# Layer norm, selective state-space scan, and routed low-rank gated output

A Trainium2 kernel in raw Bass, and a series of changes to it. Each change is traced through the code, then its result is given.

The kernel first layer-normalises 16 token tiles, transposes them into `xn_d`, and scales the low-rank features `z_t` by routing weights that are computed once for all tokens. It then walks `slots()`, where each slot overlaps the projection and convolution of chunk `cx`, the scan of chunk `cs` and the output product of chunk `co`. The sync engine moves data, the tensor engine multiplies into PSUM, the scalar engine applies activations, the vector engine runs the convolution and the scan, and GpSimd multiplies `hb` by `cb`. Every block of 128 channels is member `j` of a pair `i`, and `pairs` issues the first and last pair separately around a `Fori`. Semaphores with cumulative counts order the engines, and `Seq` counts marked instructions so that an engine can wait for its own earlier ones.

## The inputs

The reference program's inputs, by name, type and shape:

~~~text
L0_attn_hidden_states: float32 [2, 1024, 1024]
L0_attn_W_in: float32 [4096, 1024]
L0_attn_conv_w: float32 [2048, 4]
L0_attn_conv_b: float32 [2048]
L0_attn_W_x: float32 [96, 2048]
L0_attn_W_dt: float32 [2048, 64]
L0_attn_b_dt: float32 [2048]
L0_attn_A_log: float32 [2048, 16]
L0_attn_D: float32 [2048]
L0_attn_W_out: float32 [1024, 2048]
L0_ffn_W: float32 [1024, 1024]
L0_ffn_b: float32 [1024]
L0_ffn_A: float32 [1024, 32]
L0_ffn_Bmat: float32 [32, 1024]
L0_ffn_LiMEs: float32 [8, 32]
~~~

## The kernel

This version passes the check below.

~~~python
from contextlib import ExitStack
import concourse.bass as bass
from concourse import mybir
F32 = mybir.dt.float32
ALU = mybir.AluOpType
ACT = mybir.ActivationFunctionType
AX = mybir.AxisListType
P = 128
BATCH, L, H = 2, 1024, 1024
D_IN, N, K_CONV, R = 2048, 16, 4, 64
E, RANK = 8, 32
TOK = BATCH * L
T = 512
NC = TOK // T
HALVES = L // T
KH = H // P
MT = D_IN // P
OT = H // P
SS = R + 2 * N
TT = TOK // P
NA = P // 2
U = 2
NU = N // U
PAIRS = MT // 2
WX = KH * P
WXX = WX + SS
WXW = WXX + K_CONV + 1
SP_A, SP_B, SP_D, SP_W = 0, N, N + 1, N + 2
SPW = SP_W + P
FW = KH * P + P + 1
HALO = K_CONV - 1
class Seq:
    def __init__(self, eng, sem):
        self.eng, self.sem, self.base, self.turn, self.n = eng, sem, 0, 0, 0
    def start(self, per, turn):
        self.per, self.turn, self.n = per, turn, 0
    def end(self, turns):
        assert self.n == self.per, (self.n, self.per)
        self.base += self.per * turns
    def did(self, ins):
        ins.then_inc(self.sem, 1)
        self.n += 1
    def wait(self):
        self.eng.wait_ge(self.sem, self.turn * self.per + (self.base + self.n))
def build(nc, x, xt, w_in, w_s, w_g, w_o, w_f, w8, a_r, lime, lime_t, b8, ident, blk, out):
    ctx = ExitStack()
    with ctx:
        sb = lambda name, shape: ctx.enter_context(nc.sbuf_tensor(name, shape, F32))
        sem = lambda name: ctx.enter_context(nc.semaphore(name))
        dram = lambda name, shape: nc.dram_tensor(name, shape, F32, kind="Internal").ap()
        xn_d = dram("xn_d", (TT, P, KH, P))
        zp_d = dram("zp_d", (NC, RANK, T))
        u_d = dram("u_d", (NC, MT, P, T))
        sg_d = dram("sg_d", (NC, MT, P, T))
        g_d = dram("g_d", (NC, OT, P, T))
        y_d = dram("y_d", (NC, MT, P, T))
        bc_d = dram("bc_d", (NC, 2, N * T))
        idt = sb("idt", [P, P])
        blkt = sb("blkt", [SS, SS])
        eps = sb("eps", [P, 3])
        bb = sb("bb", [P, N, T])
        cb = sb("cb", [P, N, T])
        hb = sb("hb", [P, 2, U, T])
        da = sb("da", [P, 2, U, T])
        yb = sb("yb", [P, MT, T])
        xn = sb("xn", [P, KH, T])
        zp = sb("zp", [RANK, T])
        wx = sb("wx", [P, 2, WXW])
        wg = sb("wg", [P, 2, WX])
        wf = sb("wf", [P, FW])
        wo = sb("wo", [P, MT * P])
        ws = sb("ws", [P, 2, SPW])
        xraw = sb("xraw", [P, T + HALO])
        tails = sb("tails", [P, MT, HALO])
        xc = sb("xc", [P, T])
        uo = sb("uo", [P, 2, T])
        sgo = sb("sgo", [P, T])
        fo = sb("fo", [P, T])
        ui = sb("ui", [P, 2, T])
        sgi = sb("sgi", [P, 2, T])
        rl = sb("rl", [P, T])
        lg = sb("lg", [P, T])
        ndt = sb("ndt", [P, T])
        dtu = sb("dtu", [P, T])
        aex = sb("aex", [P, 2, N])
        st = sb("st", [P, N])
        states = sb("states", [P, MT, N])
        yacc = sb("yacc", [P, T])
        yo = sb("yo", [P, T])
        xo = sb("xo", [P, T])
        go = sb("go", [P, T])
        ssr = sb("ssr", [SS, T])
        ssn = sb("ssn", [SS, T])
        ps = [ctx.enter_context(nc.psum_tensor(f"ps{k}", [P, T], F32)) for k in range(8)]
        p_x, p_g, p_dt, p_ss, p_o, p_f, p_ms, _ = ps
        flat = lambda t: t[:].rearrange("p a b -> p (a b)")
        lnx = [bb[:, 2 * j:2 * j + 2, :].rearrange("p a b -> p (a b)") for j in range(2)]
        lnn = [bb[:, 4 + 2 * j:6 + 2 * j, :].rearrange("p a b -> p (a b)") for j in range(2)]
        lnt = [bb[:, 8 + 2 * j:10 + 2 * j, :].rearrange("p a b -> p (a b)").rearrange("p (k t) -> p k t", k=KH) for j in range(2)]
        z_t = cb[0:RANK, 0:TOK // T, :].rearrange("p a b -> p (a b)")
        w8t = cb[:, 4, 0:KH * E].rearrange("p (k e) -> p k e", k=KH)
        art = cb[:, 5, 0:KH * RANK].rearrange("p (k e) -> p k e", k=KH)
        limet = cb[0:E, 6, 0:RANK]
        limett = cb[0:RANK, 6, RANK:RANK + E]
        b8t = cb[0:NA, 7, 0:E]
        w_t = cb[0:E, 8:10, :].rearrange("p a b -> p (a b)")
        rt = lambda k: cb[0:NA, 10 + k // 4, (k % 4) * TT * E:(k % 4 + 1) * TT * E].rearrange("p (a b) -> p a b", a=TT)
        small = cb[:, 14, :]
        st6 = small[:, 0:24].rearrange("p (j a b) -> p j a b", j=2, a=2)
        mv = small[:, 24:28].rearrange("p (j a) -> p j a", j=2)
        std = small[:, 28:32]
        gmx = small[0:NA, 40:48]
        r16 = lambda k: small[0:NA, 64 + 16 * k:80 + 16 * k]
        s_const, s_eps = sem("s_const"), sem("s_eps")
        ln_in = [sem("ln_in0"), sem("ln_in1")]
        ln_var, ln_std, ln_norm = sem("ln_var"), sem("ln_std"), sem("ln_norm")
        ln_tr, ln_tc, ln_zh = sem("ln_tr"), sem("ln_tc"), sem("ln_zh")
        ln_z, ln_h, ln_st = sem("ln_z"), sem("ln_h"), sem("ln_st")
        r_pe, r_act, r_dve, r_pool, r_zp = sem("r_pe"), sem("r_act"), sem("r_dve"), sem("r_pool"), sem("r_zp")
        ld_x = [sem("ld_x0"), sem("ld_x1")]
        ld_g = [sem("ld_g0"), sem("ld_g1")]
        ld_s = [sem("ld_s0"), sem("ld_s1")]
        ld_f, ld_o, ld_xn, ld_y, ld_b, ld_c = (sem(n) for n in ("ld_f", "ld_o", "ld_xn", "ld_y", "ld_b", "ld_c"))
        st_u, st_sg, st_g, st_y, st_o, st_bc = (sem(n) for n in ("st_u", "st_sg", "st_g", "st_y", "st_o", "st_bc"))
        pe_x, act_x, dve_conv, act_u, pe_ss = (sem(n) for n in ("pe_x", "act_x", "dve_conv", "act_u", "pe_ss"))
        pe_g, act_sg, pe_f, act_f = (sem(n) for n in ("pe_g", "act_sg", "pe_f", "act_f"))
        act_ss, pe_ms, act_rms, dve_ssn = (sem(n) for n in ("act_ss", "pe_ms", "act_rms", "dve_ssn"))
        pe_dt, act_sp, dve_dt, act_da, dve_h, pool_p, dve_y = (
            sem(n) for n in ("pe_dt", "act_sp", "dve_dt", "act_da", "dve_h", "pool_p", "dve_y"))
        pe_o, dve_o = sem("pe_o"), sem("dve_o")
        sp_passed, dve_passed = sem("sp_passed"), sem("dve_passed")
        act_seq, dve_seq = sem("act_seq"), sem("dve_seq")
        block = ctx.enter_context(nc.Block())
        def slots():
            for s in range(NC + 2):
                chunk = lambda c: c if 0 <= c < NC else None
                yield chunk(s), chunk(s - 1), chunk(s - 2)
        def pairs(eng, body):
            body(0, True, False, 1)
            with eng.Fori(1, PAIRS - 1) as i:
                body(i, False, False, PAIRS - 2)
            body(PAIRS - 1, False, True, 1)
        @block.sync
        def _(sp):
            def wait(s, count):
                sp.wait_ge(s, count)
                if not isinstance(count, int):
                    sp.sem_inc(sp_passed, 1)
            for dst, src in ((idt[:], ident), (blkt[:], blk), (w8t, w8), (art, a_r), (limet, lime),
                             (limett, lime_t), (b8t, b8)):
                sp.dma_start(dst, src).then_inc(s_const, 16)
            def ln_load(t, j, pair):
                sp.dma_start(lnx[j], x[t]).then_inc(ln_in[j], 16)
            ln_load(0, 0, 0)
            ln_load(1, 1, 0)
            def ln_pair(i):
                for j in range(2):
                    t = i * 2 + j
                    wait(ln_norm, t + 1)
                    wait(ln_tc, t + 1)
                    sp.dma_start(xn_d[t], lnt[j]).then_inc(ln_st, 16)
                    nxt = t + 2
                    sp.dma_start(lnx[j], x[nxt]).then_inc(ln_in[j], 16)
            ln_pair(0)
            with sp.Fori(1, TT // 2) as i:
                ln_pair(i)
            wait(ln_in[0], 16 * (TT // 2 + 1))
            wait(ln_in[1], 16 * (TT // 2 + 1))
            wait(ln_st, 16 * TT)
            wait(r_zp, 1)
            for c in range(NC):
                sp.dma_start(zp_d[c], z_t[:, c * T:(c + 1) * T]).then_inc(ln_st, 16)
            wait(ln_st, 16 * (TT + NC))
            def load_x(c, m, j, gx):
                sp.dma_start(wx[:, j, :], w_in[m]).then_inc(ld_x[j], 16)
                sp.dma_start(wg[:, j, :], w_g[m]).then_inc(ld_g[j], 16)
            def load_s(c, m, j):
                sp.dma_start(ws[:, j, :], w_s[m]).then_inc(ld_s[j], 16)
                sp.dma_start(ui[:, j, :], u_d[c, m]).then_inc(ld_s[j], 16)
                sp.dma_start(sgi[:, j, :], sg_d[c, m]).then_inc(ld_s[j], 16)
            for cx, cs, co in slots():
                if cx is not None:
                    if cx > 0:
                        wait(pe_g, MT * cx)
                        wait(pe_f, OT * cx)
                        wait(pe_ss, MT * cx)
                        wait(dve_conv, MT * cx)
                        wait(act_f, OT * cx)
                    load_x(cx, 0, 0, MT * cx)
                    sp.dma_start(wf[:], w_f[0]).then_inc(ld_f, 16)
                    for r in range(T // P):
                        sp.dma_start(xn[:, :, r * P:(r + 1) * P], xn_d[cx * (T // P) + r]).then_inc(ld_xn, 16)
                    sp.dma_start(zp[:], zp_d[cx]).then_inc(ld_xn, 16)
                if cs is not None:
                    wait(st_u, 16 * MT * (cs + 1))
                    wait(st_sg, 16 * MT * (cs + 1))
                    if cs > 0:
                        wait(dve_y, MT * cs)
                    load_s(cs, 0, 0)
                    wait(dve_ssn, cs + 1)
                    sp.dma_start(bc_d[cs].rearrange("a (n t) -> (a n) t", n=N), ssn[R:SS, :]).then_inc(st_bc, 16)
                    wait(st_bc, 16 * (cs + 1))
                    if cs > 0:
                        wait(pool_p, NU * MT * cs)
                    for h4 in range(2):
                        w = N * T // 2
                        sp.dma_start(flat(bb)[:, h4 * w:(h4 + 1) * w],
                                     bc_d[cs, 0:1, h4 * w:(h4 + 1) * w].partition_broadcast(P)).then_inc(ld_b, 16)
                        sp.dma_start(flat(cb)[:, h4 * w:(h4 + 1) * w],
                                     bc_d[cs, 1:2, h4 * w:(h4 + 1) * w].partition_broadcast(P)).then_inc(ld_c, 16)
                if co is not None:
                    wait(st_y, 16 * MT * (co + 1))
                    wait(st_g, 16 * OT * (co + 1))
                    if co > 0:
                        wait(pe_o, OT * co)
                    sp.dma_start(yb[:], y_d[co].rearrange("m p t -> p m t")).then_inc(ld_y, 16)
                def body(i, first, last, turns, cx=cx, cs=cs, co=co):
                    for j in range(2):
                        m = i * 2 + j
                        if not (last and j == 1):
                            nj = 1 - j
                            if cs is not None:
                                gs = m + MT * cs
                                if cs > 0 or not (first and j == 0):
                                    wait(dve_y, gs)
                                load_s(cs, m + 1, nj)
                            if cx is not None:
                                gx = m + MT * cx
                                if cx > 0 or not (first and j == 0):
                                    wait(pe_ss, gx)
                                    wait(pe_g, gx)
                                    wait(dve_conv, gx)
                                load_x(cx, m + 1, nj, gx + 1)
                        if cx is not None:
                            gx = m + MT * cx
                            wait(act_u, gx + 1)
                            sp.dma_start(u_d[cx, m], uo[:, j, :]).then_inc(st_u, 16)
                            wait(act_sg, gx + 1)
                            sp.dma_start(sg_d[cx, m], sgo[:]).then_inc(st_sg, 16)
                            if j == 0:
                                gf = i + OT * cx
                                wait(act_f, gf + 1)
                                sp.dma_start(g_d[cx, i], fo[:]).then_inc(st_g, 16)
                                if not last:
                                    sp.dma_start(wf[:], w_f[i + 1]).then_inc(ld_f, 16)
                        if co is not None:
                            go_n = i + OT * co
                            if j == 0:
                                if co > 0 or not first:
                                    wait(pe_o, go_n)
                                    wait(dve_o, go_n)
                                    wait(st_o, 16 * go_n)
                                sp.dma_start(wo[:], w_o[i]).then_inc(ld_o, 16)
                                sp.dma_start(xo[:], xt[co, i]).then_inc(ld_o, 16)
                                sp.dma_start(go[:], g_d[co, i]).then_inc(ld_o, 16)
                            else:
                                wait(dve_o, go_n + 1)
                                sp.dma_start(out[co, i], xo[:]).then_inc(st_o, 16)
                        if cs is not None:
                            gs = m + MT * cs
                            wait(dve_y, gs + 1)
                            sp.dma_start(y_d[cs, m], yo[:]).then_inc(st_y, 16)
                pairs(sp, body)
            sp.wait_ge(st_o, 16 * OT * NC)
        @block.tensor
        def _(pe):
            mm = nc.tensor.matmul
            pe.wait_ge(s_const, 16 * 7)
            def ln_pair(i):
                for j in range(2):
                    t = i * 2 + j
                    pe.wait_ge(ln_norm, t + 1)
                    for k in range(KH):
                        ins = nc.tensor.transpose(ps[2 * j + k // 4][:, (k % 4) * P:(k % 4 + 1) * P],
                                                  lnn[j][:, k * P:(k + 1) * P], idt[:])
                    ins.then_inc(ln_tr, 1)
                    pe.wait_ge(ln_tc, t + 1)
                    if not (isinstance(i, int) and j == 0):
                        pe.wait_ge(ln_z, t)
                        pe.wait_ge(ln_h, t)
                    for k in range(KH):
                        mm(ps[4][0:RANK, 0:P], art[:, k, :], lnt[j][:, k, :], start=(k == 0), stop=(k == KH - 1))
                    for k in range(KH):
                        ins = mm(ps[5][0:NA, 0:E], lnt[j][:, k, 1:P:2], w8t[:, k, :], start=(k == 0), stop=(k == KH - 1))
                    ins.then_inc(ln_zh, 1)
            ln_pair(0)
            with pe.Fori(1, TT // 2) as i:
                ln_pair(i)
            pe.wait_ge(ln_z, TT)
            for t in range(TT):
                ins = mm(ps[6][0:NA, t * E:(t + 1) * E], z_t[:, t * P + 1:(t + 1) * P:2], limett, start=True, stop=True)
            ins.then_inc(r_pe, 1)
            pe.wait_ge(r_dve, 10)
            for t in range(TT):
                ins = nc.tensor.transpose(ps[t // 8][0:E, (t % 8) * NA:(t % 8 + 1) * NA], rt(5)[:, t, :], idt[0:NA, 0:NA])
            ins.then_inc(r_pe, 1)
            pe.wait_ge(r_act, 4)
            for h in range(2):
                ins = mm(ps[2 + h][0:RANK, :], limet, w_t[:, h * T:(h + 1) * T], start=True, stop=True)
            ins.then_inc(r_pe, 1)
            for cx, cs, co in slots():
                if cx is not None:
                    pe.wait_ge(ld_xn, 16 * (T // P + 1) * (cx + 1))
                if cx == 0:
                    pe.wait_ge(r_zp, 1)
                def dt_product(i, j, cs=cs):
                    gs = i * 2 + (j + MT * cs)
                    pe.wait_ge(ld_s[j], (i + PAIRS * cs + 1) * 48)
                    if not (cs == 0 and isinstance(i, int) and i == 0 and j == 0):
                        pe.wait_ge(act_sp, gs)
                    mm(p_dt[:], ws[0:R, j, SP_W:SPW], ssn[0:R, :], start=True, stop=True).then_inc(pe_dt, 1)
                if cs is not None:
                    pe.wait_ge(dve_ssn, cs + 1)
                    dt_product(0, 0)
                if co is not None:
                    pe.wait_ge(ld_y, 16 * (co + 1))
                def body(i, first, last, turns, cx=cx, cs=cs, co=co):
                    for j in range(2):
                        if cs is not None and not (last and j == 1):
                            dt_product(i + (1 if j == 1 else 0), 1 - j)
                        if cx is not None:
                            gx = i * 2 + (j + MT * cx)
                            pair = i + PAIRS * cx
                            start = cx == 0 and first and j == 0
                            pe.wait_ge(ld_x[j], (pair + 1) * 16)
                            if not start:
                                pe.wait_ge(act_x, gx)
                            for k in range(KH):
                                ins = mm(p_x[:], wx[:, j, k * P:(k + 1) * P], xn[:, k, :], start=(k == 0), stop=(k == KH - 1))
                            ins.then_inc(pe_x, 1)
                            if not (first and j == 0):
                                pe.wait_ge(act_u, gx)
                                if first and j == 1 and cx > 0:
                                    pe.wait_ge(act_ss, cx)
                                mm(p_ss[0:SS, :], wx[:, 1 - j, WX:WXX], uo[:, 1 - j, :],
                                   start=(first and j == 1), stop=False).then_inc(pe_ss, 1)
                            pe.wait_ge(ld_g[j], (pair + 1) * 16)
                            if not start:
                                pe.wait_ge(act_sg, gx)
                            for k in range(KH):
                                ins = mm(p_g[:], wg[:, j, k * P:(k + 1) * P], xn[:, k, :], start=(k == 0), stop=(k == KH - 1))
                            ins.then_inc(pe_g, 1)
                            if j == 0:
                                gf = i + OT * cx
                                pe.wait_ge(ld_f, (gf + 1) * 16)
                                if not start:
                                    pe.wait_ge(act_f, gf)
                                for k in range(KH):
                                    mm(p_f[:], wf[:, k * P:(k + 1) * P], xn[:, k, :], start=(k == 0), stop=False)
                                mm(p_f[:], wf[0:RANK, KH * P:KH * P + P], zp[:], start=False, stop=True).then_inc(pe_f, 1)
                        if co is not None and j == 1:
                            go_n = i + OT * co
                            pe.wait_ge(ld_o, (go_n + 1) * 48)
                            if not (co == 0 and first):
                                pe.wait_ge(dve_o, go_n)
                            for k in range(MT):
                                ins = mm(p_o[:], wo[:, k * P:(k + 1) * P], yb[:, k, :], start=(k == 0), stop=(k == MT - 1))
                            ins.then_inc(pe_o, 1)
                pairs(pe, body)
                if cx is not None:
                    pe.wait_ge(act_u, MT * (cx + 1))
                    mm(p_ss[0:SS, :], wx[:, 1, WX:WXX], uo[:, 1, :], start=False, stop=True).then_inc(pe_ss, 1)
                    pe.wait_ge(act_ss, cx + 1)
                    mm(p_ms[0:SS, :], blkt[:], ssn[:], start=True, stop=True).then_inc(pe_ms, 1)
        @block.scalar
        def _(act):
            seq = Seq(act, act_seq)
            f = nc.scalar.activation
            act.wait_ge(s_eps, 1)
            def ln_pair(i):
                for j in range(2):
                    t = i * 2 + j
                    act.wait_ge(ln_var, t + 1)
                    f(std[:, j:j + 1], mv[:, j, 1:2], ACT.Sqrt, bias=eps[:, 0:1]).then_inc(ln_std, 1)
                    act.wait_ge(ln_tr, t + 1)
                    if not (isinstance(i, int) and j == 0):
                        act.wait_ge(ln_st, t * 16)
                    for h in range(2):
                        ins = nc.scalar.copy(lnt[j][:, 4 * h:4 * h + 4, :], ps[2 * j + h][:].rearrange("p (a b) -> p a b", a=4))
                    ins.then_inc(ln_tc, 1)
                    act.wait_ge(ln_zh, t + 1)
                    nc.scalar.copy(z_t[:, bass.ds(t * P, P)], ps[4][0:RANK, 0:P]).then_inc(ln_z, 1)
            ln_pair(0)
            with act.Fori(1, TT // 2) as i:
                ln_pair(i)
            act.wait_ge(r_dve, 1)
            f(rt(2), rt(0), ACT.Abs).then_inc(r_act, 1)
            f(rt(3), rt(1), ACT.Abs).then_inc(r_act, 1)
            act.wait_ge(r_dve, 4)
            f(rt(2), rt(3), ACT.Exp).then_inc(r_act, 1)
            act.wait_ge(r_dve, 7)
            f(rt(3), rt(0), ACT.Exp, scale=-2.0).then_inc(r_dve, 1)
            act.wait_ge(r_pe, 2)
            for h in range(2):
                ins = nc.scalar.copy(w_t[:, h * T:(h + 1) * T], ps[h][0:E, :])
            ins.then_inc(r_act, 1)
            for cx, cs, co in slots():
                def softplus(i, j, cs=cs):
                    gs = i * 2 + (j + MT * cs)
                    act.wait_ge(pe_dt, gs + 1)
                    act.wait_ge(ld_s[j], (i + PAIRS * cs + 1) * 48)
                    if not (cs == 0 and isinstance(i, int) and i == 0 and j == 0):
                        act.wait_ge(dve_dt, gs)
                    b = ws[:, j, SP_B:SP_B + 1]
                    f(rl[:], p_dt[:], ACT.Relu, bias=b)
                    seq.did(f(lg[:], p_dt[:], ACT.Abs, bias=b))
                    seq.wait()
                    seq.did(f(lg[:], lg[:], ACT.Exp, scale=-1.0))
                    f(aex[:, j, :], ws[:, j, SP_A:SP_A + N], ACT.Exp)
                    seq.wait()
                    f(lg[:], lg[:], ACT.Ln, bias=eps[:, 2:3]).then_inc(act_sp, 1)
                if cs is not None:
                    seq.start(2, 0)
                    softplus(0, 0)
                    seq.end(1)
                def body(i, first, last, turns, cx=cx, cs=cs, co=co):
                    seq.start(0 if cs is None else 2 * (1 if last else 2), i - 1 if turns > 1 else 0)
                    for j in range(2):
                        if cs is not None:
                            gs = i * 2 + (j + MT * cs)
                            for q in range(NU):
                                if q == 0:
                                    act.wait_ge(dve_dt, gs + 1)
                                    act.wait_ge(act_sp, gs + 1)
                                if q == 2 and not (last and j == 1):
                                    softplus(i + (1 if j == 1 else 0), 1 - j)
                                if not (cs == 0 and first and j == 0 and q < 2):
                                    act.wait_ge(dve_h, gs * NU + (q - 1))
                                for n in range(U):
                                    ins = f(da[:, q % 2, n, :], ndt[:], ACT.Exp, scale=aex[:, j, q * U + n:q * U + n + 1])
                                ins.then_inc(act_da, 1)
                        if cx is not None:
                            gx = i * 2 + (j + MT * cx)
                            start = cx == 0 and first and j == 0
                            act.wait_ge(pe_x, gx + 1)
                            if not start:
                                act.wait_ge(dve_conv, gx)
                            nc.scalar.copy(xraw[:, HALO:], p_x[:]).then_inc(act_x, 1)
                            act.wait_ge(dve_conv, gx + 1)
                            if not (cx == 0 and first):
                                act.wait_ge(pe_ss, gx - 1)
                                act.wait_ge(st_u, (gx - 1) * 16)
                            f(uo[:, j, :], xc[:], ACT.Silu).then_inc(act_u, 1)
                            act.wait_ge(pe_g, gx + 1)
                            if not start:
                                act.wait_ge(st_sg, gx * 16)
                            f(sgo[:], p_g[:], ACT.Silu).then_inc(act_sg, 1)
                            if j == 0:
                                gf = i + OT * cx
                                act.wait_ge(pe_f, gf + 1)
                                if not start:
                                    act.wait_ge(st_g, gf * 16)
                                f(fo[:], p_f[:], ACT.Silu, bias=wf[:, FW - 1:FW]).then_inc(act_f, 1)
                    seq.end(turns)
                pairs(act, body)
                if cx is not None:
                    act.wait_ge(pe_ss, MT * (cx + 1))
                    if cs is not None:
                        act.wait_ge(pe_dt, MT * (cs + 1))
                        act.wait_ge(st_bc, 16 * (cs + 1))
                    nc.scalar.copy(ssr[:], p_ss[0:SS, :])
                    f(ssn[:], p_ss[0:SS, :], ACT.Square).then_inc(act_ss, 1)
                    act.wait_ge(pe_ms, cx + 1)
                    f(ssn[:], p_ms[0:SS, :], ACT.Sqrt, bias=eps[0:SS, 1:2]).then_inc(act_rms, 1)
        @block.vector
        def _(dve):
            v = nc.vector
            seq = Seq(dve, dve_seq)
            v.memset(eps[:, 0:1], 1e-5)
            v.memset(eps[:, 1:2], 1e-6)
            v.memset(eps[:, 2:3], 1.0).then_inc(s_eps, 1)
            dve.wait_ge(s_const, 16 * 7)
            def ln_pair(i):
                seq.start(6, i - 1 if not isinstance(i, int) else 0)
                for j in range(2):
                    t = i * 2 + j
                    dve.wait_ge(ln_in[j], (i + 1) * 16)
                    for h in range(2):
                        ins = v.bn_stats(st6[:, j, h, :], lnx[j][:, h * 512:(h + 1) * 512])
                    seq.did(ins)
                    seq.wait()
                    dve.sem_inc(dve_passed, 1)
                    v.bn_aggr(mv[:, j, :], st6[:, j, :, :].rearrange("p a b -> p (a b)")).then_inc(ln_var, 1)
                    dve.wait_ge(ln_std, t + 1)
                    seq.did(v.reciprocal(std[:, 2 + j:3 + j], std[:, j:j + 1]))
                    seq.wait()
                    v.tensor_scalar(lnn[j], lnx[j], mv[:, j, 0:1], std[:, 2 + j:3 + j], ALU.subtract, ALU.mult).then_inc(ln_norm, 1)
                    dve.wait_ge(ln_zh, t + 1)
                    v.tensor_tensor(rt(0)[:, bass.ds(t, 1), :].rearrange("p a b -> p (a b)"), ps[5][0:NA, 0:E], b8t, ALU.add).then_inc(ln_h, 1)
                    seq.did(v.tensor_copy(gmx[:, 7:8], b8t[:, 0:1]))
                seq.end(1 if isinstance(i, int) else TT // 2 - 1)
            ln_pair(0)
            with dve.Fori(1, TT // 2) as i:
                ln_pair(i)
            n_r = [0]
            def did(ins):
                ins.then_inc(r_dve, 1)
                n_r[0] += 1
                dve.wait_ge(r_dve, n_r[0])
            bc = lambda a: a.rearrange("p (a b) -> p a b", b=1).broadcast_to([NA, TT, E])
            dve.wait_ge(r_pe, 1)
            dve.wait_ge(ln_h, TT)
            did(v.tensor_copy(rt(1), ps[6][0:NA, 0:TT * E].rearrange("p (a b) -> p a b", a=TT)))
            dve.wait_ge(r_act, 2)
            v.tensor_reduce(gmx[:, 0:1], rt(2), AX.XY, ALU.max)
            did(v.tensor_reduce(gmx[:, 1:2], rt(3), AX.XY, ALU.max))
            dve.wait_ge(r_pool, 1)
            seq.start(17, 0)
            step = lambda ins: (seq.did(ins), seq.wait())
            step(v.tensor_scalar(gmx[:, 4:6], gmx[:, 2:4], 1e-6, None, ALU.max))
            step(v.reciprocal(gmx[:, 0:2], gmx[:, 4:6]))
            step(v.tensor_scalar(gmx[:, 2:4], gmx[:, 0:2], 0.5, None, ALU.mult))
            step(v.tensor_scalar(rt(0), rt(0), gmx[:, 2:3], None, ALU.mult))
            step(v.tensor_scalar(rt(1), rt(1), gmx[:, 3:4], None, ALU.mult))
            did(v.tensor_tensor(rt(3), rt(1), rt(0), ALU.add))
            step(v.tensor_reduce(r16(0), rt(3), AX.X, ALU.max))
            did(v.tensor_tensor(rt(3), rt(3), bc(r16(0)), ALU.subtract))
            dve.wait_ge(r_act, 3)
            did(v.tensor_reduce(r16(1), rt(2), AX.X, ALU.add))
            step(v.reciprocal(r16(2), r16(1)))
            did(v.tensor_tensor(rt(1), rt(2), bc(r16(2)), ALU.mult))
            for t in range(TT):
                ins = v.max(rt(4)[:, t, :], rt(1)[:, t, :])
            step(ins)
            did(v.tensor_tensor(rt(0), rt(1), rt(4)[:, :, 1:2].broadcast_to([NA, TT, E]), ALU.subtract))
            dve.wait_ge(r_dve, 8)
            step(v.tensor_scalar(rt(3), rt(3), 1.0, None, ALU.add))
            step(v.reciprocal(rt(2), rt(3)))
            step(v.tensor_tensor(rt(0), rt(1), rt(2), ALU.mult))
            step(v.tensor_reduce(r16(3), rt(0), AX.X, ALU.add))
            step(v.tensor_scalar(r16(4), r16(3), 1e-9, None, ALU.add))
            step(v.reciprocal(r16(5), r16(4)))
            step(v.tensor_tensor(rt(5), rt(0), bc(r16(5)), ALU.mult))
            step(v.tensor_copy(gmx[:, 6:7], gmx[:, 4:5]))
            step(v.tensor_copy(gmx[:, 6:7], gmx[:, 4:5]))
            seq.end(1)
            v.tensor_copy(gmx[:, 6:7], gmx[:, 4:5]).then_inc(r_dve, 2)
            dve.wait_ge(r_pe, 3)
            for h in range(2):
                zv = z_t[:, h * L:(h + 1) * L].rearrange("p (a b) -> p a b", b=2)
                pm = ps[2 + h][0:RANK, :].rearrange("p (a b) -> p a b", b=1).broadcast_to([RANK, T, 2])
                ins = v.scalar_tensor_tensor(zv, pm, 0.5, zv, ALU.mult, ALU.mult)
            ins.then_inc(r_zp, 1)
            for cx, cs, co in slots():
                def dt(i, j, cs=cs):
                    gs = i * 2 + (j + MT * cs)
                    dve.wait_ge(act_sp, gs + 1)
                    dve.wait_ge(ld_s[j], (i + PAIRS * cs + 1) * 48)
                    seq.wait()
                    seq.did(v.scalar_tensor_tensor(ndt[:], rl[:], -1.0, lg[:], ALU.mult, ALU.subtract))
                    seq.wait()
                    v.scalar_tensor_tensor(dtu[:], ndt[:], -1.0, ui[:, j, :], ALU.mult, ALU.mult).then_inc(dve_dt, 1)
                if cs is not None:
                    seq.start(1, 0)
                    dt(0, 0)
                    seq.end(1)
                    dve.wait_ge(ld_b, 32 * (cs + 1))
                def body(i, first, last, turns, cx=cx, cs=cs, co=co):
                    carried = cs is not None and cs % HALVES > 0
                    carries = cs is not None and cs % HALVES < HALVES - 1
                    per = 0
                    if cs is not None:
                        per += 2 * (carried + NU + NU * U + 2 * NU - 1 + 1) + 2 - last
                    if cx is not None:
                        per += 2 * (1 + K_CONV)
                    if co is not None:
                        per += 1
                    seq.start(per, i - 1 if turns > 1 else 0)
                    for j in range(2):
                        m = i * 2 + j
                        if cs is not None:
                            gs = i * 2 + (j + MT * cs)
                            def add_up(q):
                                dve.wait_ge(pool_p, gs * NU + (q + 1))
                                p0, p1 = hb[:, q % 2, 0, :], hb[:, q % 2, 1, :]
                                if q == 0:
                                    if not (cs == 0 and first and j == 0):
                                        dve.wait_ge(dve_y, gs)
                                    seq.did(v.tensor_tensor(yacc[:], p0, p1, ALU.add))
                                    return
                                seq.did(v.tensor_tensor(p0, p0, p1, ALU.add))
                                seq.wait()
                                seq.did(v.tensor_tensor(yacc[:], yacc[:], p0, ALU.add))
                            if carried:
                                seq.did(v.tensor_scalar(st[:], states[:, bass.ds(m, 1), :].rearrange("p a b -> p (a b)"), 1.0, None, ALU.mult))
                            for q in range(NU):
                                hq = hb[:, q % 2]
                                if q == 0:
                                    dve.wait_ge(dve_dt, gs + 1)
                                if q > 0:
                                    seq.wait()
                                w = dtu[:].rearrange("p (a t) -> p a t", a=1).broadcast_to([P, U, T])
                                seq.did(v.tensor_tensor(hq, w, bb[:, q * U:(q + 1) * U, :], ALU.mult))
                                seq.wait()
                                dve.wait_ge(act_da, gs * NU + (q + 1))
                                for n in range(U):
                                    init = st[:, q * U + n:q * U + n + 1] if carried else 0.0
                                    seq.did(v.tensor_tensor_scan(hq[:, n, :], da[:, q % 2, n, :], hq[:, n, :], init, ALU.mult, ALU.add))
                                seq.wait()
                                v.tensor_copy(st[:, q * U:(q + 1) * U], hq[:, :, T - 1:T].rearrange("p a b -> p (a b)")).then_inc(dve_h, 1)
                                if q > 0:
                                    add_up(q - 1)
                            if carries:
                                dve.wait_ge(dve_h, gs * NU + NU)
                                v.tensor_scalar(states[:, bass.ds(m, 1), :].rearrange("p a b -> p (a b)"), st[:], 1.0, None, ALU.mult)
                            if not (last and j == 1):
                                dt(i + (1 if j == 1 else 0), 1 - j)
                        if cx is not None:
                            gx = i * 2 + (j + MT * cx)
                            dve.wait_ge(act_x, gx + 1)
                            if not (cx == 0 and first and j == 0):
                                dve.wait_ge(act_u, gx)
                            dve.wait_ge(ld_x[j], (i + PAIRS * cx + 1) * 16)
                            if not (cx == 0 and first and j == 0):
                                dve.wait_ge(dve_conv, gx)
                            if cx % HALVES == 0:
                                seq.did(v.memset(xraw[:, 0:HALO], 0.0))
                            else:
                                seq.did(v.tensor_scalar(xraw[:, 0:HALO], tails[:, bass.ds(m, 1), :].rearrange("p a b -> p (a b)"), 1.0, None, ALU.mult))
                            seq.wait()
                            tap = lambda k: wx[:, j, WXX + k:WXX + k + 1]
                            seq.did(v.tensor_scalar(xc[:], xraw[:, 0:T], tap(0), tap(K_CONV), ALU.mult, ALU.add))
                            for k in range(1, K_CONV):
                                seq.wait()
                                seq.did(v.scalar_tensor_tensor(xc[:], xraw[:, k:k + T], tap(k), xc[:], ALU.mult, ALU.add))
                            seq.wait()
                            v.tensor_scalar(tails[:, bass.ds(m, 1), :].rearrange("p a b -> p (a b)"), xraw[:, T:T + HALO], 1.0, None, ALU.mult).then_inc(dve_conv, 1)
                        if cs is not None:
                            add_up(NU - 1)
                            seq.wait()
                            seq.did(v.scalar_tensor_tensor(yacc[:], ui[:, j, :], ws[:, j, SP_D:SP_D + 1], yacc[:], ALU.mult, ALU.add))
                            seq.wait()
                            if not (cs == 0 and first and j == 0):
                                dve.wait_ge(st_y, gs * 16)
                            v.tensor_tensor(yo[:], yacc[:], sgi[:, j, :], ALU.mult).then_inc(dve_y, 1)
                        if co is not None and j == 1:
                            go_n = i + OT * co
                            dve.wait_ge(pe_o, go_n + 1)
                            dve.wait_ge(ld_o, (go_n + 1) * 48)
                            seq.did(v.tensor_tensor(go[:], p_o[:], go[:], ALU.mult))
                            seq.wait()
                            v.tensor_tensor(xo[:], xo[:], go[:], ALU.add).then_inc(dve_o, 1)
                    seq.end(turns)
                pairs(dve, body)
                if cx is not None:
                    dve.wait_ge(act_rms, cx + 1)
                    seq.start(1, 0)
                    seq.did(v.reciprocal(ssn[:], ssn[:]))
                    seq.wait()
                    v.tensor_tensor(ssn[:], ssn[:], ssr[:], ALU.mult).then_inc(dve_ssn, 1)
                    seq.end(1)
        @block.gpsimd
        def _(pool):
            pool.wait_ge(r_dve, 2)
            nc.gpsimd.partition_all_reduce(gmx[:, 2:4], gmx[:, 0:2], NA, bass.bass_isa.ReduceOp.max).then_inc(r_pool, 1)
            for cx, cs, co in slots():
                if cs is None:
                    continue
                pool.wait_ge(ld_c, 32 * (cs + 1))
                def body(i, first, last, turns, cs=cs):
                    for j in range(2):
                        gs = i * 2 + (j + MT * cs)
                        for q in range(NU):
                            pool.wait_ge(dve_h, gs * NU + (q + 1))
                            nc.gpsimd.tensor_tensor(hb[:, q % 2], hb[:, q % 2], cb[:, q * U:(q + 1) * U, :], ALU.mult).then_inc(pool_p, 1)
                pairs(pool, body)
_OUTS = ("out", (NC, OT, P, T))
def kernel(L0_attn_hidden_states, L0_attn_W_in, L0_attn_conv_w, L0_attn_conv_b, L0_attn_W_x, L0_attn_W_dt,
           L0_attn_b_dt, L0_attn_A_log, L0_attn_D, L0_attn_W_out, L0_ffn_W, L0_ffn_b, L0_ffn_A, L0_ffn_Bmat,
           L0_ffn_LiMEs):
    import numpy as np
    import concourse.bacc as bacc
    from concourse.bass_utils import run_bass_kernel_spmd
    def tiles(w, k):
        return w.reshape(-1, P, k, P).transpose(0, 3, 2, 1).reshape(-1, P, k * P)
    def cols(v):
        return v.reshape(-1, P, v.size // v.shape[0])
    x = L0_attn_hidden_states.reshape(TOK, H)
    f32 = x.dtype
    w_in = tiles(L0_attn_W_in, KH)
    w_dt = np.zeros((MT, P, P), f32)
    w_dt[:, :R] = L0_attn_W_dt.reshape(MT, P, R).transpose(0, 2, 1)
    b_mat = np.zeros((OT, P, P), f32)
    b_mat[:, :RANK] = L0_ffn_Bmat.reshape(RANK, OT, P).transpose(1, 0, 2)
    blk = np.zeros((SS, SS), f32)
    for a, n in ((0, R), (R, N), (R + N, N)):
        blk[a:a + n, a:a + n] = 1.0 / n
    arrays = {
        "x": np.concatenate([x.reshape(TT, P, H), x.reshape(TT, P, H)[:2]]),
        "xt": x.reshape(NC, T, OT, P).transpose(0, 2, 3, 1),
        "w_in": np.concatenate([w_in[:MT], L0_attn_W_x.T.reshape(MT, P, SS), cols(L0_attn_conv_w),
                                cols(L0_attn_conv_b)], axis=2),
        "w_s": np.concatenate([cols(L0_attn_A_log), cols(L0_attn_b_dt), cols(L0_attn_D), w_dt], axis=2),
        "w_g": w_in[MT:],
        "w_o": tiles(L0_attn_W_out, MT),
        "w_f": np.concatenate([tiles(L0_ffn_W, KH), b_mat, cols(L0_ffn_b)], axis=2),
        "w8": L0_ffn_W[:E].reshape(E, KH, P).transpose(2, 1, 0),
        "a_r": L0_ffn_A.reshape(KH, P, RANK).transpose(1, 0, 2),
        "lime": L0_ffn_LiMEs,
        "lime_t": L0_ffn_LiMEs.T,
        "b8": np.broadcast_to(L0_ffn_b[:E], (NA, E)),
        "ident": np.eye(P, dtype=f32),
        "blk": blk,
    }
    nc = bacc.Bacc("TRN2", target_bir_lowering=False, num_devices=1)
    arrays = {k: np.ascontiguousarray(v) for k, v in arrays.items()}
    args = [nc.dram_tensor(k, v.shape, F32, kind="ExternalInput").ap() for k, v in arrays.items()]
    out = nc.dram_tensor(_OUTS[0], _OUTS[1], F32, kind="ExternalOutput").ap()
    build(nc, *args, out)
    r = run_bass_kernel_spmd(nc, [arrays], core_ids=[0]).results[0]["out"]
    return r.transpose(0, 3, 1, 2).reshape(BATCH, L, H)
~~~

## The check

Each version is built for the chip and then run in the instruction-level simulator with its race detector on. The run must end, and the outputs must be finite and agree with the reference within bounds. A version can fail by a data race (a PSUM bank conflict among them), a semaphore race, a deadlock, NaN or inf, wrong values, a read of memory that it has not written, or a refusal by the build. The simulator fills memory that was never written with NaN and refuses most reads of bytes that still belong to an earlier tile.

## Change 1, to the kernel above

~~~diff
--- before.py
+++ after.py
@@ -153,7 +153,7 @@
                 sp.dma_start(lnx[j], x[t]).then_inc(ln_in[j], 16)
             ln_load(0, 0, 0)
             ln_load(1, 1, 0)
-            def ln_pair(i):
+            with sp.Fori(0, TT // 2) as i:
                 for j in range(2):
                     t = i * 2 + j
                     wait(ln_norm, t + 1)
@@ -161,9 +161,6 @@
                     sp.dma_start(xn_d[t], lnt[j]).then_inc(ln_st, 16)
                     nxt = t + 2
                     sp.dma_start(lnx[j], x[nxt]).then_inc(ln_in[j], 16)
-            ln_pair(0)
-            with sp.Fori(1, TT // 2) as i:
-                ln_pair(i)
             wait(ln_in[0], 16 * (TT // 2 + 1))
             wait(ln_in[1], 16 * (TT // 2 + 1))
             wait(ln_st, 16 * TT)
@@ -266,7 +263,7 @@
         def _(pe):
             mm = nc.tensor.matmul
             pe.wait_ge(s_const, 16 * 7)
-            def ln_pair(i):
+            with pe.Fori(0, TT // 2) as i:
                 for j in range(2):
                     t = i * 2 + j
                     pe.wait_ge(ln_norm, t + 1)
@@ -275,17 +272,13 @@
                                                   lnn[j][:, k * P:(k + 1) * P], idt[:])
                     ins.then_inc(ln_tr, 1)
                     pe.wait_ge(ln_tc, t + 1)
-                    if not (isinstance(i, int) and j == 0):
-                        pe.wait_ge(ln_z, t)
-                        pe.wait_ge(ln_h, t)
+                    pe.wait_ge(ln_z, t)
+                    pe.wait_ge(ln_h, t)
                     for k in range(KH):
                         mm(ps[4][0:RANK, 0:P], art[:, k, :], lnt[j][:, k, :], start=(k == 0), stop=(k == KH - 1))
                     for k in range(KH):
                         ins = mm(ps[5][0:NA, 0:E], lnt[j][:, k, 1:P:2], w8t[:, k, :], start=(k == 0), stop=(k == KH - 1))
                     ins.then_inc(ln_zh, 1)
-            ln_pair(0)
-            with pe.Fori(1, TT // 2) as i:
-                ln_pair(i)
             pe.wait_ge(ln_z, TT)
             for t in range(TT):
                 ins = mm(ps[6][0:NA, t * E:(t + 1) * E], z_t[:, t * P + 1:(t + 1) * P:2], limett, start=True, stop=True)
@@ -367,7 +360,7 @@
             seq = Seq(act, act_seq)
             f = nc.scalar.activation
             act.wait_ge(s_eps, 1)
-            def ln_pair(i):
+            with act.Fori(0, TT // 2) as i:
                 for j in range(2):
                     t = i * 2 + j
                     act.wait_ge(ln_var, t + 1)
@@ -380,9 +373,6 @@
                     ins.then_inc(ln_tc, 1)
                     act.wait_ge(ln_zh, t + 1)
                     nc.scalar.copy(z_t[:, bass.ds(t * P, P)], ps[4][0:RANK, 0:P]).then_inc(ln_z, 1)
-            ln_pair(0)
-            with act.Fori(1, TT // 2) as i:
-                ln_pair(i)
             act.wait_ge(r_dve, 1)
             f(rt(2), rt(0), ACT.Abs).then_inc(r_act, 1)
             f(rt(3), rt(1), ACT.Abs).then_inc(r_act, 1)
@@ -470,8 +460,8 @@
             v.memset(eps[:, 1:2], 1e-6)
             v.memset(eps[:, 2:3], 1.0).then_inc(s_eps, 1)
             dve.wait_ge(s_const, 16 * 7)
-            def ln_pair(i):
-                seq.start(6, i - 1 if not isinstance(i, int) else 0)
+            with dve.Fori(0, TT // 2) as i:
+                seq.start(6, i)
                 for j in range(2):
                     t = i * 2 + j
                     dve.wait_ge(ln_in[j], (i + 1) * 16)
@@ -488,10 +478,7 @@
                     dve.wait_ge(ln_zh, t + 1)
                     v.tensor_tensor(rt(0)[:, bass.ds(t, 1), :].rearrange("p a b -> p (a b)"), ps[5][0:NA, 0:E], b8t, ALU.add).then_inc(ln_h, 1)
                     seq.did(v.tensor_copy(gmx[:, 7:8], b8t[:, 0:1]))
-                seq.end(1 if isinstance(i, int) else TT // 2 - 1)
-            ln_pair(0)
-            with dve.Fori(1, TT // 2) as i:
-                ln_pair(i)
+                seq.end(TT // 2)
             n_r = [0]
             def did(ins):
                 ins.then_inc(r_dve, 1)
~~~

The change runs the layer-norm loop from zero inside `Fori` on the sync, tensor, scalar and vector engines, replacing the separately issued first pair, and makes the tensor engine's `ln_z` and `ln_h` waits unconditional. Two things are to be checked: whether `seq.start(6, i)` and `seq.end(TT // 2)` yield `dve_seq` targets matching its increments, and whether the `ln_z`, `ln_h` and `ln_st` waits at `t = 0` can be met.

The vector body calls `seq.did` three times per `j`: after the `v.bn_stats` loop, on `v.reciprocal`, and on the `tensor_copy` into `gmx[:, 7:8]`. That makes six per pass, the number that `end` asserts. `base` is 0 and `turn` is `i`, so each `seq.wait()` asks for 6i plus the marks already issued in that pass. Pass i starts with exactly 6i increments behind it. `seq.end(TT // 2)` adds 6 × 8 = 48 to `base`, the loop's total on `dve_seq`, so `seq.start(17, 0)` continues from the true count.

At `t = 0` the tensor engine asks `ln_z` and `ln_h` for at least 0, which holds before any increment. In the scalar engine `isinstance(i, int)` is false for a loop variable, so `act.wait_ge(ln_st, t * 16)` is issued and also asks for 0.

At `t = 1`, `ln_z` and `ln_h` need 1, from tile 0's instructions, which follow a wait for `ln_zh` at 1. `ln_st` needs 16, from the `xn_d[0]` store, which sync issues once `ln_norm` and `ln_tc` are 1. No count depends on a later tile.

Verdict: it passes the check.

Result: the version passed the check.

## Change 2, on top of change 1

~~~diff
--- before.py
+++ after.py
@@ -366,8 +366,7 @@
                     act.wait_ge(ln_var, t + 1)
                     f(std[:, j:j + 1], mv[:, j, 1:2], ACT.Sqrt, bias=eps[:, 0:1]).then_inc(ln_std, 1)
                     act.wait_ge(ln_tr, t + 1)
-                    if not (isinstance(i, int) and j == 0):
-                        act.wait_ge(ln_st, t * 16)
+                    act.wait_ge(ln_st, t * 16)
                     for h in range(2):
                         ins = nc.scalar.copy(lnt[j][:, 4 * h:4 * h + 4, :], ps[2 * j + h][:].rearrange("p (a b) -> p a b", a=4))
                     ins.then_inc(ln_tc, 1)
@@ -598,8 +597,6 @@
                             if not (cx == 0 and first and j == 0):
                                 dve.wait_ge(act_u, gx)
                             dve.wait_ge(ld_x[j], (i + PAIRS * cx + 1) * 16)
-                            if not (cx == 0 and first and j == 0):
-                                dve.wait_ge(dve_conv, gx)
                             if cx % HALVES == 0:
                                 seq.did(v.memset(xraw[:, 0:HALO], 0.0))
                             else:
~~~

The change makes the scalar engine's `ln_st` wait unconditional in the layer-norm loop and removes the vector engine's `dve_conv` wait ahead of the write to `xraw[:, 0:HALO]`. Two things are to be checked: whether the remaining waits order the previous block's accesses to `xraw` and `tails` before that write and the `tails` read, and whether the `ln_st` wait at `t = 0` can be met.

In block `gx - 1` the vector engine reads `xraw` in four tap instructions, each marked by `seq.did`, then waits and copies the last columns into `tails` with `.then_inc(dve_conv, 1)`. So `dve_conv` at `gx` means that every `xraw` access and every `tails` write of blocks 0 to `gx - 1` has finished. The Trainium skill's page "VectorE: DVE Perf Modes" says that issue order alone does not make a same-engine read-after-write safe; with no explicit drain between these instructions, a wait has to carry this order here.

One does. Before the `xraw[:, 0:HALO]` write stands `dve.wait_ge(act_x, gx + 1)`. The scalar copy that makes that increment follows `act.wait_ge(dve_conv, gx)`, under the same exception for the very first block. Reaching `act_x` at `gx + 1` therefore includes `dve_conv` at `gx`, which covers the `tails` entry written 16 blocks earlier too.

In the scalar loop `i` comes from `Fori`, so `isinstance(i, int)` was already false and the wait was already issued on every pass. At `t = 0` it asks for 0, which always holds; at `t = 1` it asks for 16, from the first `xn_d` store.

Verdict: it passes the check.

Result: the version passed the check.

## Change 3, on top of change 2

~~~diff
--- before.py
+++ after.py
@@ -459,8 +459,8 @@
             v.memset(eps[:, 1:2], 1e-6)
             v.memset(eps[:, 2:3], 1.0).then_inc(s_eps, 1)
             dve.wait_ge(s_const, 16 * 7)
-            with dve.Fori(0, TT // 2) as i:
-                seq.start(6, i)
+            def ln_pair(i):
+                seq.start(6, i - 1 if not isinstance(i, int) else 0)
                 for j in range(2):
                     t = i * 2 + j
                     dve.wait_ge(ln_in[j], (i + 1) * 16)
@@ -477,7 +477,10 @@
                     dve.wait_ge(ln_zh, t + 1)
                     v.tensor_tensor(rt(0)[:, bass.ds(t, 1), :].rearrange("p a b -> p (a b)"), ps[5][0:NA, 0:E], b8t, ALU.add).then_inc(ln_h, 1)
                     seq.did(v.tensor_copy(gmx[:, 7:8], b8t[:, 0:1]))
-                seq.end(TT // 2)
+                seq.end(1 if isinstance(i, int) else TT // 2 - 1)
+            ln_pair(0)
+            with dve.Fori(1, TT // 2) as i:
+                ln_pair(i)
             n_r = [0]
             def did(ins):
                 ins.then_inc(r_dve, 1)
@@ -597,6 +600,8 @@
                             if not (cx == 0 and first and j == 0):
                                 dve.wait_ge(act_u, gx)
                             dve.wait_ge(ld_x[j], (i + PAIRS * cx + 1) * 16)
+                            if not (cx == 0 and first and j == 0):
+                                dve.wait_ge(dve_conv, gx)
                             if cx % HALVES == 0:
                                 seq.did(v.memset(xraw[:, 0:HALO], 0.0))
                             else:
~~~

The change issues the vector engine's first layer-norm pair through `ln_pair(0)` and the rest through a `Fori` from one, and adds a `dve_conv` wait before the write to `xraw[:, 0:HALO]`. Two things are to be checked: whether the two `seq.end` calls keep `dve_seq` targets and the other engines' layer-norm counts in step, and whether the added `dve_conv` wait counts only earlier increments.

`ln_pair(0)` has an integer `i`, so `turn` is 0; its six marks match `per`, and `seq.end(1)` sets `base` to 6. In the `Fori`, `turn` is `i - 1`, so a wait asks for 6(i − 1) + 6 + n = 6i + n. Pass i starts with 6i increments done. The second `end` adds 6 × 7, which gives 48, the real total on `dve_seq`.

Both forms compute `t = i * 2 + j`, so `ln_var`, `ln_norm` and `ln_h` receive 2 increments and then 14, which is 16 in the same order of `t`. The other engines loop from 0 and wait on the same `t + 1` or `t`. A semaphore count depends on how many times the incrementing instructions run, here 16 in both forms, not on whether they stand inside a loop.

`dve_conv` rises once per block, on the `tails` write. Before block `gx` the vector engine has issued `gx` such writes, and its own comes after the added wait. At `cx = 1`, `i = 0`, `j = 0` the target is 16, and chunk 0 gave 16. The guard leaves out `gx = 0`. The wait adds no `seq.did`, so `per` still counts ten convolution marks per pair.

Verdict: it passes the check.

Result: the version passed the check.

## Change 4, on top of change 2

~~~diff
--- before.py
+++ after.py
@@ -153,7 +153,7 @@
                 sp.dma_start(lnx[j], x[t]).then_inc(ln_in[j], 16)
             ln_load(0, 0, 0)
             ln_load(1, 1, 0)
-            with sp.Fori(0, TT // 2) as i:
+            def ln_pair(i):
                 for j in range(2):
                     t = i * 2 + j
                     wait(ln_norm, t + 1)
@@ -597,6 +597,8 @@
                             if not (cx == 0 and first and j == 0):
                                 dve.wait_ge(act_u, gx)
                             dve.wait_ge(ld_x[j], (i + PAIRS * cx + 1) * 16)
+                            if not (cx == 0 and first and j == 0):
+                                dve.wait_ge(dve_conv, gx)
                             if cx % HALVES == 0:
                                 seq.did(v.memset(xraw[:, 0:HALO], 0.0))
                             else:
~~~

The change replaces the sync engine's layer-norm loop header `with sp.Fori(0, TT // 2) as i:` with `def ln_pair(i):`, and adds a `dve_conv` wait on the vector engine before the write to `xraw[:, 0:HALO]`. Two things are to be checked: whether the sync engine still issues the transfers that bring `ln_in` and `ln_st` to their awaited counts, and whether the added `dve_conv` wait counts only earlier increments.

`ln_load(0, 0, 0)` and `ln_load(1, 1, 0)` put 16 on each `ln_in`. The stores to `xn_d` and the loads of `x[nxt]` now stand in the body of `ln_pair`, and no line of the sync block calls `ln_pair`. Defining it issues nothing. The next sync instruction is `wait(ln_in[0], 16 * (TT // 2 + 1))`, which asks for 144. `ln_in[0]` is 16, and the eight transfers that would add 128 were never issued. Sync stops there, since no other engine adds to it.

The others stop behind the missing stores. Tile 0 passes, because the scalar engine's `ln_st` target is 0. For tile 1 it needs 16, but `ln_st` is 0, so it never makes the second `ln_tc` increment. The tensor engine waits for `ln_tc` at 2, the vector engine for `ln_zh` at 2, and GpSimd for `r_dve` at 2.

The added `dve_conv` wait asks for `gx`, the number of blocks the vector engine has already issued, so it counts only earlier increments. The vector engine stops in layer norm, before reaching it.

Verdict: it deadlocks.

Result: the version deadlocked.

~~~text
DeadlockException: Deadlock detected!
simulate(): machine quiescent with 10 timeline(s) still parked — deadlock:
  The program has branches, so an instruction said to be still to come may never run.
  Core 0: SP is stuck at I-63 (EventSemaphore, just before kernel.py:169): ln_in0 (Sem102) is 16 and must be >= 144. Everything found on this core that adds to it has run; SP I-59 (DMACopy, kernel.py:153) is the last in program order.
  Core 0: PL is stuck at I-8202 (PartitionAllReduce, kernel.py:641): r_dve (Sem115) is 0 and must be >= 2. DVE I-4037 (TensorCopy, kernel.py:489) would add 1, but comes 6 instructions after I-8927, where DVE is stuck; 8 more instructions would add to it.
[cut]
~~~
